# Rescheduling of the second half's index spreads, one-hot builds, look-ups and cross indices, with the index arithmetic rewritten

A Trainium2 kernel in raw Bass, reviewed for correctness before it was run.

## The reference

~~~python
import numpy as np
import jax
import jax.numpy as jnp
def _softmax(x, axis=-1):
    return jax.nn.softmax(x, axis=axis)
def _gelu(x):
    return jax.nn.gelu(x, approximate=True)
def _silu(x):
    return jax.nn.silu(x)
def _sigmoid(x):
    return jax.nn.sigmoid(x)
def _layernorm(x, axis=-1, eps=1e-05):
    m = jnp.mean(x, axis=axis, keepdims=True)
    v = jnp.var(x, axis=axis, keepdims=True)
    return (x - m) / jnp.sqrt(v + eps)
def _scatter_add(tgt, idx, src, axis=0):
    return tgt.at[idx].add(src)
def _segment_sum(src, seg, n):
    return jax.ops.segment_sum(src, seg, n)
kernel_name = 'mk_rec_standalone_d1_rec_r8_69416d'
def setup_inputs(seed: int=0):
    np.random.seed(seed)
    _w = jnp.asarray
    def _rec_inputs():
        import jax
        import jax.numpy as jnp
        _rk = jax.random.key(seed)
        r_dense = -0.00338568 + 1.0005 * jax.random.normal(jax.random.fold_in(_rk, 1), (2048, 13), jnp.float32)
        r_s0 = jax.random.randint(jax.random.fold_in(_rk, 2), (2048,), 13, 999973, jnp.int32)
        r_s1 = jax.random.randint(jax.random.fold_in(_rk, 3), (2048,), 17, 199980, jnp.int32)
        r_s2 = jax.random.randint(jax.random.fold_in(_rk, 4), (2048,), 9, 99996, jnp.int32)
        r_s3 = jax.random.randint(jax.random.fold_in(_rk, 5), (2048,), 0, 375, jnp.int32)
        r_s4 = jax.random.randint(jax.random.fold_in(_rk, 6), (2048,), 0, 375, jnp.int32)
        r_s5 = jax.random.randint(jax.random.fold_in(_rk, 7), (2048,), 0, 1000, jnp.int32)
        r_s6 = jax.random.randint(jax.random.fold_in(_rk, 8), (2048,), 0, 500, jnp.int32)
        r_s7 = jax.random.randint(jax.random.fold_in(_rk, 9), (2048,), 0, 100, jnp.int32)
        return (r_dense, r_s0, r_s1, r_s2, r_s3, r_s4, r_s5, r_s6, r_s7)
    r_dense, r_s0, r_s1, r_s2, r_s3, r_s4, r_s5, r_s6, r_s7 = _rec_inputs()
    def _L0_rec_setup():
        import jax, jax.numpy as jnp
        import numpy as np
        B = 2048
        D = 64
        ND = 13
        VOCABS = [125000, 25000, 12500, 375, 375, 1000, 500, 100]
        H_IN = (len(VOCABS) + 1) * D
        key = jax.random.key(seed)
        ks = jax.random.split(key, 40)
        inp = {'dense': jax.random.normal(ks[0], (B, ND), jnp.float32)}
        for i, v in enumerate(VOCABS):
            inp[f's{i}'] = jax.random.randint(ks[1 + i], (B,), 0, v)
            inp[f'E{i}'] = jax.random.normal(ks[9 + i], (v, D), jnp.float32) * 0.01
            inp[f'w{i}'] = jax.random.normal(ks[17 + i], (v, 1), jnp.float32) * 0.01
        inp['wc0'] = jax.random.normal(ks[25], (VOCABS[3] * VOCABS[4], 1), jnp.float32) * 0.01
        inp['wc1'] = jax.random.normal(ks[26], (VOCABS[5] * VOCABS[6], 1), jnp.float32) * 0.01
        inp['Wd_deep'] = jax.random.normal(ks[27], (ND, D), jnp.float32) * 0.05
        inp['Wd_wide'] = jax.random.normal(ks[28], (ND, 1), jnp.float32) * 0.05
        inp['W1'] = jax.random.normal(ks[29], (H_IN, 512), jnp.float32) * 0.02
        inp['W2'] = jax.random.normal(ks[30], (512, 256), jnp.float32) * 0.02
        inp['W3'] = jax.random.normal(ks[31], (256, 1), jnp.float32) * 0.02
        inp['bias'] = jnp.zeros((1, 1), jnp.float32)
        return inp
    _L0_rec_all = _L0_rec_setup()
    _L0_rec_in = {k: v for k, v in _L0_rec_all.items() if k in ('E0', 'E1', 'E2', 'E3', 'E4', 'E5', 'E6', 'E7', 'w0', 'w1', 'w2', 'w3', 'w4', 'w5', 'w6', 'w7', 'wc0', 'wc1', 'Wd_deep', 'Wd_wide', 'W1', 'W2', 'W3', 'bias')}
    del _L0_rec_all
    return {'r_dense': r_dense, 'r_s0': r_s0, 'r_s1': r_s1, 'r_s2': r_s2, 'r_s3': r_s3, 'r_s4': r_s4, 'r_s5': r_s5, 'r_s6': r_s6, 'r_s7': r_s7, 'L0_rec_E0': _L0_rec_in['E0'], 'L0_rec_E1': _L0_rec_in['E1'], 'L0_rec_E2': _L0_rec_in['E2'], 'L0_rec_E3': _L0_rec_in['E3'], 'L0_rec_E4': _L0_rec_in['E4'], 'L0_rec_E5': _L0_rec_in['E5'], 'L0_rec_E6': _L0_rec_in['E6'], 'L0_rec_E7': _L0_rec_in['E7'], 'L0_rec_w0': _L0_rec_in['w0'], 'L0_rec_w1': _L0_rec_in['w1'], 'L0_rec_w2': _L0_rec_in['w2'], 'L0_rec_w3': _L0_rec_in['w3'], 'L0_rec_w4': _L0_rec_in['w4'], 'L0_rec_w5': _L0_rec_in['w5'], 'L0_rec_w6': _L0_rec_in['w6'], 'L0_rec_w7': _L0_rec_in['w7'], 'L0_rec_wc0': _L0_rec_in['wc0'], 'L0_rec_wc1': _L0_rec_in['wc1'], 'L0_rec_Wd_deep': _L0_rec_in['Wd_deep'], 'L0_rec_Wd_wide': _L0_rec_in['Wd_wide'], 'L0_rec_W1': _L0_rec_in['W1'], 'L0_rec_W2': _L0_rec_in['W2'], 'L0_rec_W3': _L0_rec_in['W3'], 'L0_rec_bias': _L0_rec_in['bias']}
def reference(r_dense, r_s0, r_s1, r_s2, r_s3, r_s4, r_s5, r_s6, r_s7, L0_rec_E0, L0_rec_E1, L0_rec_E2, L0_rec_E3, L0_rec_E4, L0_rec_E5, L0_rec_E6, L0_rec_E7, L0_rec_w0, L0_rec_w1, L0_rec_w2, L0_rec_w3, L0_rec_w4, L0_rec_w5, L0_rec_w6, L0_rec_w7, L0_rec_wc0, L0_rec_wc1, L0_rec_Wd_deep, L0_rec_Wd_wide, L0_rec_W1, L0_rec_W2, L0_rec_W3, L0_rec_bias):
    import jax
    import jax.numpy as jnp
    def _L0_rec_ref(dense, s0, s1, s2, s3, s4, s5, s6, s7, E0, E1, E2, E3, E4, E5, E6, E7, w0, w1, w2, w3, w4, w5, w6, w7, wc0, wc1, Wd_deep, Wd_wide, W1, W2, W3, bias):
        import jax, jax.numpy as jnp
        import numpy as np
        B = 2048
        D = 64
        ND = 13
        VOCABS = [125000, 25000, 12500, 375, 375, 1000, 500, 100]
        H_IN = (len(VOCABS) + 1) * D
        S = [s0, s1, s2, s3, s4, s5, s6, s7]
        E = [E0, E1, E2, E3, E4, E5, E6, E7]
        w = [w0, w1, w2, w3, w4, w5, w6, w7]
        wide = dense @ Wd_wide
        for si, wi in zip(S, w):
            wide = wide + wi[si]
        wide = wide + wc0[S[3] * VOCABS[4] + S[4]]
        wide = wide + wc1[S[5] * VOCABS[6] + S[6]]
        deep_in = jnp.concatenate([dense @ Wd_deep] + [Ei[si] for Ei, si in zip(E, S)], axis=1)
        h = jax.nn.relu(deep_in @ W1)
        h = jax.nn.relu(h @ W2)
        deep = h @ W3
        return bias + deep + wide
    y = _L0_rec_ref(r_dense, r_s0, r_s1, r_s2, r_s3, r_s4, r_s5, r_s6, r_s7, L0_rec_E0, L0_rec_E1, L0_rec_E2, L0_rec_E3, L0_rec_E4, L0_rec_E5, L0_rec_E6, L0_rec_E7, L0_rec_w0, L0_rec_w1, L0_rec_w2, L0_rec_w3, L0_rec_w4, L0_rec_w5, L0_rec_w6, L0_rec_w7, L0_rec_wc0, L0_rec_wc1, L0_rec_Wd_deep, L0_rec_Wd_wide, L0_rec_W1, L0_rec_W2, L0_rec_W3, L0_rec_bias)
    return y
_drawn_inputs = setup_inputs
def setup_inputs(seed=0):
    import zlib
    import numpy as np
    out = dict(_drawn_inputs(seed))
    spreads = {}
    factors = {'L0_rec_E0': 8.0,
     'L0_rec_E1': 8.0,
     'L0_rec_E2': 8.0,
     'L0_rec_E3': 8.0,
     'L0_rec_E4': 8.0,
     'L0_rec_E5': 8.0,
     'L0_rec_E6': 8.0,
     'L0_rec_E7': 8.0,
     'L0_rec_Wd_deep': 7.114,
     'L0_rec_W1': 5.509,
     'L0_rec_W2': 5.635,
     'L0_rec_W3': 5.254,
     'L0_rec_w0': 22.994,
     'L0_rec_w1': 7.08,
     'L0_rec_w2': 8.0,
     'L0_rec_w3': 8.0,
     'L0_rec_w4': 8.0,
     'L0_rec_w5': 8.0,
     'L0_rec_w6': 8.0,
     'L0_rec_w7': 8.0,
     'L0_rec_wc0': 8.0,
     'L0_rec_wc1': 8.0}
    for name, (base, spread) in spreads.items():
        noise = np.random.default_rng([zlib.crc32(name.encode()), seed]).standard_normal(out[name].shape)
        drawn = base * np.exp(spread * noise) if base else spread * noise
        out[name] = jnp.asarray(drawn.astype(out[name].dtype))
    for name, factor in factors.items():
        out[name] = (out[name] * factor).astype(out[name].dtype)
    return out
~~~

## The kernel before

This version passed the check below.

~~~python
import numpy as np
import concourse.bass as bass
from concourse import mybir
from contextlib import ExitStack
P = 128
BATCH = 2048
D = 64
ND = 13
VOCABS = [125000, 25000, 12500, 375, 375, 1000, 500, 100]
H1, H2 = 512, 256
GATHERED = [0, 1, 2, 5]
LOOKED_UP = [3, 4, 6, 7]
FIELDS = GATHERED + LOOKED_UP
NG, NL, NF = len(GATHERED), len(LOOKED_UP), len(FIELDS)
ROW = D + 1
CROSSES = [(3, 4), (5, 6)]
NX = len(CROSSES)
SPLIT = 3
TILES = BATCH // P
BLOCK = 512
BT = BLOCK // P
BLOCKS = BATCH // BLOCK
PAIR = 2 * BLOCK
PT = 2 * BT
CHUNKS = [-(-VOCABS[f] // P) for f in LOOKED_UP]
CHUNK0 = [sum(CHUNKS[:i]) for i in range(NL)]
NCH = sum(CHUNKS)
GROUPS = [[0, 1], [2, 3]]
NGR = len(GROUPS)
UNITS = NGR * PT
BUILT = [c + n for c, n in zip(CHUNK0, CHUNKS)]
LOOK_BANKS = 3
SPREADS = NL * 2
KB = NF * D // P
TURN_ORDER = [2, 0, 3, 1]
M1, M2 = H1 // P, H2 // P
TURNS = M1 + M2
NROWS = SPLIT * SPLIT * ND
DFOLD = 8
WDENSE_AFTER, FIRST_TURN_AFTER = [10, 12], 12
MERGED = 10
WARM_UP = 8
ONEHOT_SLOTS = [range(0, 3), range(3, 6), range(6, 8), range(8, 11)]
LOOK_SLOTS = [range(0, 0)] * 2 + [range(0, 2), range(2, 4), range(4, 7), range(7, 10), range(10, 12), range(12, 14),
                                  range(14, 16)]
def slot(slots, n):
    return slots[n] if n < len(slots) else range(0)
WDENSE_AFTER, FIRST_TURN_AFTER = [10, 12], 12
MERGED = 10
WARM_UP = 8
SPREAD_SLOTS = [range(0, 3), range(3, 6), range(6, 8)]
ONEHOT_SLOTS = [range(0, 0), range(0, 3), range(3, 6), range(6, 8), range(8, 11)]
LOOK_SLOTS = [range(0, 0)] * 3 + [range(0, 3), range(3, 6), range(6, 9), range(9, 12), range(12, 14),
                                  range(14, 16)]
def slot(slots, n):
    return slots[n] if n < len(slots) else range(0)
def program(nc, index, dense_t, big, small, wc, wd_deep_t, wd_wide, w1, w2, w3, bias, out):
    f32, bf16, f16, i32 = mybir.dt.float32, mybir.dt.bfloat16, mybir.dt.float16, mybir.dt.int32
    f32r = mybir.dt.float32r
    ALU, ACT, AX = mybir.AluOpType, mybir.ActivationFunctionType, mybir.AxisListType
    dense_dram = nc.dram_tensor("dense_dram", (SPLIT, ND, BATCH), bf16, kind="Internal").ap()
    with ExitStack() as ctx:
        def sb(name, shape, dt):
            return ctx.enter_context(nc.sbuf_tensor(name, shape, dt))
        def pb(name, shape):
            return ctx.enter_context(nc.psum_tensor(name, shape, f32))
        def sem(name):
            return ctx.enter_context(nc.semaphore(name))
        idx_raw = sb("idx_raw", [P, NF, TILES], i32)
        idx_f = sb("idx_f", [P, NF + NX, TILES], f32)
        idx_wrap = sb("idx_wrap", [P, NF + NX, TILES], f32)
        idx_sum = sb("idx_sum", [P, NF + NX, TILES], f32)
        vocab = sb("vocab", [P, NF + NX, TILES], f32)
        vocab_last = sb("vocab_last", [P, NF + NX, TILES], f32)
        idx_gather = sb("idx_gather", [P, NG, TILES], i32)
        idx_cross = sb("idx_cross", [P, NX, TILES], i32)
        idx_look = sb("idx_look", [P, NL, TILES], f16)
        idx_bc = sb("idx_bc", [P, NL, PAIR], f16)
        zero = sb("zero", [P, P], f32)
        zero16 = sb("zero16", [P, BLOCK], bf16)
        ident = sb("ident", [P, P], f32)
        ident16 = sb("ident16", [P, P], f16)
        row_id = sb("row_id", [P, max(CHUNKS)], f32)
        table = sb("table", [P, NCH, ROW], f32)
        table_parts = sb("table_parts", [P, NCH, SPLIT, ROW], bf16)
        onehot = sb("onehot", [P, NCH, PAIR], bf16)
        dense_sb = sb("dense_sb", [ND * DFOLD, BATCH // DFOLD], f32)
        dense_parts = sb("dense_parts", [ND * DFOLD, SPLIT, BATCH // DFOLD], bf16)
        dense_stack = sb("dense_stack", [NROWS, BATCH], bf16)
        wd_sb = sb("wd_sb", [D, ND], f32)
        wd_rep = sb("wd_rep", [D, SPLIT * SPLIT, ND], f32)
        take_rest = sb("take_rest", [NROWS, SPLIT - 1], f32)
        w1d_sb = sb("w1d_sb", [D, H1], f32)
        wdense = sb("wdense", [NROWS, H1 + 1], f32)
        wdense_parts = sb("wdense_parts", [NROWS, SPLIT - 1, H1 + 1], bf16)
        wdense_stack = sb("wdense_stack", [NROWS, H1 + 1], bf16)
        w1_sb = sb("w1_sb", [P, KB, H1], f32)
        w1_hi = sb("w1_hi", [P, KB, H1], f32r)
        w1_lo = sb("w1_lo", [P, KB, H1], f32r)
        w2_sb = sb("w2_sb", [P, M1, H2], f32)
        w2_hi = sb("w2_hi", [P, M1, H2], f32r)
        w2_lo = sb("w2_lo", [P, M1, H2], f32r)
        w3_sb = sb("w3_sb", [P, M2], f32)
        bias_sb = sb("bias_sb", [P, 1], f32)
        x = sb("x", [P, TILES, NF * ROW], f32)
        xt_hi = [sb(f"xt_hi{h}", [P, KB, BLOCK], f32r) for h in range(2)]
        xt_lo = [sb(f"xt_lo{h}", [P, KB, BLOCK], f32r) for h in range(2)]
        h1_hi = sb("h1_hi", [P, M1, BLOCK], f32r)
        h1_lo = sb("h1_lo", [P, M1, BLOCK], f32r)
        h2 = sb("h2", [P, M2, BLOCK], f32)
        h2_first = sb("h2_first", [P, BLOCK], f32)
        h2_w3 = sb("h2_w3", [P, BLOCK], f32)
        ones = sb("ones", [P, 1], f32)
        wide = sb("wide", [P, TILES], f32)
        cross = sb("cross", [P, NX, TILES], f32)
        cross_sum = sb("cross_sum", [P, TILES], f32)
        wide_sum = sb("wide_sum", [P, TILES], f32)
        result = sb("result", [P, TILES], f32)
        look_ps = [pb(f"look_ps{k}", [P, BLOCK]) for k in range(LOOK_BANKS)]
        tr_ps = [pb(f"tr_ps{k}", [P, BLOCK]) for k in range(2)]
        mm_ps = [pb(f"mm_ps{k}", [P, BLOCK]) for k in range(2)]
        deep_ps = pb("deep_ps", [P, 2, TILES])
        index_loaded = sem("index_loaded")
        table_loaded = [sem(f"table_loaded{k}") for k in range(2)]
        dense_loaded = sem("dense_loaded")
        wd_loaded = sem("wd_loaded")
        wide_weight_loaded = sem("wide_weight_loaded")
        wd_replicated = sem("wd_replicated")
        take_rest_ready = sem("take_rest_ready")
        ones_ready = sem("ones_ready")
        w1_loaded = sem("w1_loaded")
        w2_loaded = sem("w2_loaded")
        w3_loaded = sem("w3_loaded")
        bias_loaded = sem("bias_loaded")
        zero_ready = sem("zero_ready")
        warm_up_ready = sem("warm_up_ready")
        ident_ready = sem("ident_ready")
        row_id_ready = sem("row_id_ready")
        vocab_ready = sem("vocab_ready")
        index_ready = sem("index_ready")
        index_spread = sem("index_spread")
        index_copied = sem("index_copied")
        wdense_done = sem("wdense_done")
        wdense_copied = sem("wdense_copied")
        table_a_rounded = sem("table_a_rounded")
        table_first_ready = sem("table_first_ready")
        table_rounded, table_rest, table_last = sem("table_rounded"), sem("table_rest"), sem("table_last")
        dense_rounded, dense_rest, dense_last = sem("dense_rounded"), sem("dense_rest"), sem("dense_last")
        wdense_rounded, wdense_rest, wdense_last = sem("wdense_rounded"), sem("wdense_rest"), sem("wdense_last")
        dense_stored = sem("dense_stored")
        dense_stacked = sem("dense_stacked")
        w1_high = sem("w1_high")
        w1_low = sem("w1_low")
        w2_high = sem("w2_high")
        w2_low = sem("w2_low")
        rows_gathered = [[sem(f"rows_gathered{b}_{k}") for k in range(NG // 2)] for b in range(BLOCKS)]
        cross_gathered = sem("cross_gathered")
        onehot_ready = sem("onehot_ready")
        looked_up = sem("looked_up")
        rows_copied = sem("rows_copied")
        rows_summed = sem("rows_summed")
        turned = sem("turned")
        turned_high = sem("turned_high")
        turned_low = sem("turned_low")
        layer_done = sem("layer_done")
        layer1_low = sem("layer1_low")
        layer_high = sem("layer_high")
        dense_wide_done = sem("dense_wide_done")
        h2_used = sem("h2_used")
        h2_summed = sem("h2_summed")
        deep_done = sem("deep_done")
        wide_ready = sem("wide_ready")
        vector_step = sem("vector_step")
        result_ready = sem("result_ready")
        result_stored = sem("result_stored")
        CA = CHUNK0[GROUPS[0][-1]] + CHUNKS[GROUPS[0][-1]]
        table_a, table_a_parts = table[:, 0:CA], [table_parts[:, 0:CA, i, :] for i in range(SPLIT)]
        table_b, table_b_parts = table[:, CA:], [table_parts[:, CA:, i, :] for i in range(SPLIT)]
        dense_in, dense_in_parts = dense_sb[:], [dense_parts[:, i, :] for i in range(SPLIT)]
        def unit(n):
            return n // PT, n % PT
        def halves(b, m):
            return (0, 1) if (b, m) == (BLOCKS - 1, M2 - 1) else (None,)
        def samples(half):
            return slice(0, BLOCK) if half is None else slice(half * BLOCK // 2, (half + 1) * BLOCK // 2)
        def result_bank(n, half=None):
            return tr_ps[0] if half == 1 else mm_ps[n % 2]
        def merged(pair, n):
            return pair == 0 and n < MERGED
        def written(pair, n):
            kind = merged(pair, n)
            count = sum(merged(p, i) == kind for p in range(pair + 1) for i in range(UNITS if p < pair else n + 1))
            return (rows_copied if kind else rows_summed), count
        def turns_after(b, m):
            return [(), (0,), (1,), (), (2,), (3,)][m] if b + 1 < BLOCKS else ()
        def spread_bank(pair, n):
            return (look_ps + tr_ps + mm_ps + tr_ps)[n] if pair == 0 else look_ps[(UNITS + n) % LOOK_BANKS]
        block = ctx.enter_context(nc.Block())
        @block.sync
        def _(sp):
            sp.dma_start(idx_raw[:], index).then_inc(index_loaded, 16)
            sp.dma_start(table[:, 0:CA], small[:, 0:CA]).then_inc(table_loaded[0], 16)
            sp.dma_start(table[:, CA:], small[:, CA:]).then_inc(table_loaded[1], 16)
            sp.dma_start(wd_sb[:], wd_deep_t).then_inc(wd_loaded, 16)
            sp.dma_start(w1d_sb[:], w1[0:D, :]).then_inc(wd_loaded, 16)
            sp.dma_start(dense_sb[:], dense_t.rearrange("k (b n) -> (k b) n", b=DFOLD)).then_inc(dense_loaded, 16)
            sp.dma_start(w1_sb[:], w1[D:, :].rearrange("(k p) n -> p k n", p=P)).then_inc(w1_loaded, 16)
            sp.dma_start(w2_sb[:], w2.rearrange("(k p) n -> p k n", p=P)).then_inc(w2_loaded, 16)
            for r in range(0, NROWS, ND):
                sp.dma_start(wdense[r:r + ND, H1:H1 + 1], wd_wide).then_inc(wide_weight_loaded, 16)
            sp.dma_start(w3_sb[:], w3).then_inc(w3_loaded, 16)
            sp.dma_start(bias_sb[:], bias.to_broadcast([P, 1])).then_inc(bias_loaded, 16)
            sp.wait_ge(dense_last, 1)
            sp.dma_start(dense_dram.rearrange("s k (b n) -> (k b) s n", b=DFOLD), dense_parts[:])\
              .then_inc(dense_stored, 16)
            sp.wait_ge(dense_stored, 16)
            for b in range(SPLIT):
                r = b * SPLIT * ND
                sp.dma_start(dense_stack[r:r + SPLIT * ND, :], dense_dram.rearrange("s k n -> (s k) n"))\
                  .then_inc(dense_stacked, 16)
            sp.wait_ge(result_ready, 1)
            sp.dma_start(out, result[:]).then_inc(result_stored, 16)
            sp.wait_ge(result_stored, 16)
        @block.gpsimd
        def _(pool):
            nc.gpsimd.memset(zero[:], 0.0).then_inc(zero_ready, 1)
            nc.gpsimd.iota(row_id[:], pattern=[[P, max(CHUNKS)]], base=0, channel_multiplier=1,
                           allow_small_or_imprecise_dtypes=True).then_inc(row_id_ready, 1)
            pool.wait_ge(zero_ready, 1)
            for m in (ident16, ident):
                nc.gpsimd.affine_select(out=m[:], in_=zero[:], compare_op=ALU.not_equal, fill=1.0, base=0,
                                        pattern=[[-1, P]], channel_multiplier=1).then_inc(ident_ready, 1)
            nc.gpsimd.memset(ones[:], 1.0).then_inc(ones_ready, 1)
            pool.wait_ge(index_ready, 2)
            for b in range(BLOCKS):
                for pair in range(NG // 2):
                    for t in range(b * BT, (b + 1) * BT):
                        for g in (2 * pair, 2 * pair + 1):
                            nc.gpsimd.indirect_dma_start(
                                out=x[:, t, g * ROW:(g + 1) * ROW], out_offset=None, in_=big[g],
                                in_offset=bass.IndirectOffsetOnAxis(ap=idx_gather[:, g, t:t + 1], axis=0),
                            ).then_inc(rows_gathered[b][pair], 16)
            pool.wait_ge(index_ready, 3)
            for c in range(NX):
                for t in range(TILES):
                    nc.gpsimd.indirect_dma_start(
                        out=cross[:, c, t:t + 1], out_offset=None, in_=wc[c],
                        in_offset=bass.IndirectOffsetOnAxis(ap=idx_cross[:, c, t:t + 1], axis=0),
                    ).then_inc(cross_gathered, 16)
        @block.scalar
        def _(act):
            def copy_spread(pair, n):
                i, h = n // 2, n % 2
                act.wait_ge(index_spread, pair * SPREADS + n + 1)
                if pair and h == 0:
                    act.wait_ge(onehot_ready, BUILT[i])
                nc.scalar.copy(idx_bc[:, i, h * BLOCK:(h + 1) * BLOCK], spread_bank(pair, n)[:])\
                    .then_inc(index_copied, 1)
            def turned_hi(b, q):
                n = b * KB + q
                act.wait_ge(turned, n + 1)
                nc.scalar.copy(xt_hi[b % 2][:, TURN_ORDER[q], :], tr_ps[n % 2][:]).then_inc(turned_high, 1)
            def relu(n, dst, half=None):
                act.wait_ge(layer_done, n + 1 + (half == 1))
                s = samples(half)
                nc.scalar.activation(dst[:, s], result_bank(n, half)[:, s], ACT.Relu).then_inc(layer_high, 1)
            def weight_high(q):
                g = TURN_ORDER[q]
                nc.scalar.copy(w1_hi[:, g, :], w1_sb[:, g, :]).then_inc(w1_high, 1)
            def copy_rows(n):
                k, t = unit(n)
                lo, hi = (NG + GROUPS[k][0]) * ROW, (NG + GROUPS[k][-1] + 1) * ROW
                act.wait_ge(looked_up, n + 1)
                nc.scalar.copy(x[:, t, lo:hi], look_ps[n % LOOK_BANKS][:, 0:hi - lo]).then_inc(rows_copied, 1)
            act.wait_ge(table_loaded[0], 16)
            nc.scalar.copy(table_a_parts[0], table_a).then_inc(table_a_rounded, 1)
            for n in range(4):
                copy_spread(0, n)
            act.wait_ge(table_loaded[1], 16)
            nc.scalar.copy(table_b_parts[0], table_b).then_inc(table_rounded, 1)
            for n in range(4, SPREADS):
                copy_spread(0, n)
            act.wait_ge(wd_loaded, 32)
            nc.scalar.copy(wd_rep[:], wd_sb[:].unsqueeze(1).to_broadcast([D, SPLIT * SPLIT, ND]))\
                .then_inc(wd_replicated, 1)
            act.wait_ge(table_rest, 1)
            nc.scalar.copy(table_b_parts[1], table_b).then_inc(table_rounded, 1)
            copy_rows(0)
            copy_rows(1)
            act.wait_ge(dense_loaded, 16)
            nc.scalar.copy(dense_in_parts[0], dense_in).then_inc(dense_rounded, 1)
            act.wait_ge(w1_loaded, 16)
            weight_high(0)
            copy_rows(2)
            copy_rows(3)
            act.wait_ge(dense_rest, 1)
            nc.scalar.copy(dense_in_parts[1], dense_in).then_inc(dense_rounded, 1)
            copy_rows(4)
            copy_rows(5)
            weight_high(1)
            act.wait_ge(wdense_done, 1)
            nc.scalar.copy(wdense[:, 0:H1], mm_ps[1][0:NROWS, :]).then_inc(wdense_copied, 1)
            act.wait_ge(wdense_copied, 1)
            act.wait_ge(wide_weight_loaded, 16 * SPLIT * SPLIT)
            copy_rows(6)
            copy_rows(7)
            nc.scalar.copy(wdense_parts[:, 0, :], wdense[:]).then_inc(wdense_rounded, 1)
            for n in range(PT, MERGED):
                copy_rows(n)
            act.wait_ge(wdense_rest, 1)
            nc.scalar.copy(wdense_parts[:, 1, :], wdense[:]).then_inc(wdense_rounded, 1)
            turned_hi(0, 0)
            weight_high(2)
            turned_hi(0, 1)
            weight_high(3)
            copy_spread(1, 0)
            turned_hi(0, 2)
            copy_spread(1, 1)
            copy_spread(1, 2)
            turned_hi(0, 3)
            for n in range(3, SPREADS):
                copy_spread(1, n)
            act.wait_ge(w2_loaded, 16)
            nc.scalar.copy(w2_hi[:], w2_sb[:]).then_inc(w2_high, 1)
            for b in range(BLOCKS):
                for m in range(M1):
                    n = b * TURNS + m
                    relu(n, h1_hi[:, m, :])
                    for g in turns_after(b, m):
                        turned_hi(b + 1, g)
                for m in range(M2):
                    if b > 0:
                        act.wait_ge(h2_used, (b - 1) * M2 + m + 1)
                    for half in halves(b, m):
                        relu(b * TURNS + M1 + m, h2[:, m, :], half)
                    for g in turns_after(b, M1 + m):
                        turned_hi(b + 1, g)
        @block.vector
        def _(dve):
            steps = [0]
            def step(ins):
                steps[0] += 1
                ins.then_inc(vector_step, 1)
                dve.wait_ge(vector_step, steps[0])
            nc.vector.memset(zero16[:], 0.0).then_inc(warm_up_ready, 1)
            sizes = [VOCABS[f] for f in FIELDS] + [VOCABS[a] * VOCABS[b] for a, b in CROSSES]
            for k, v in enumerate(sizes):
                nc.vector.memset(vocab[:, k, :], float(v)).then_inc(vocab_ready, 1)
                nc.vector.memset(vocab_last[:, k, :], float(v - 1)).then_inc(vocab_ready, 1)
            dve.wait_ge(index_loaded, 16)
            step(nc.vector.tensor_copy(idx_f[:, 0:NF, :], idx_raw[:]))
            for c, (a, b) in enumerate(CROSSES):
                ins = nc.vector.scalar_tensor_tensor(
                    out=idx_f[:, NF + c, :], in0=idx_f[:, FIELDS.index(a), :], scalar=float(VOCABS[b]),
                    in1=idx_f[:, FIELDS.index(b), :], op0=ALU.mult, op1=ALU.add)
            step(ins)
            dve.wait_ge(vocab_ready, 2 * len(sizes))
            step(nc.vector.scalar_tensor_tensor(out=idx_wrap[:], in0=idx_f[:], scalar=0.0, in1=vocab[:],
                                                op0=ALU.is_lt, op1=ALU.mult))
            step(nc.vector.tensor_tensor(idx_sum[:], idx_wrap[:], idx_f[:], ALU.add))
            for dst, lo, hi in ((idx_look, NG, NF), (idx_gather, 0, NG), (idx_cross, NF, NF + NX)):
                nc.vector.scalar_tensor_tensor(out=dst[:], in0=idx_sum[:, lo:hi], scalar=0.0,
                                               in1=vocab_last[:, lo:hi], op0=ALU.max, op1=ALU.min)\
                    .then_inc(index_ready, 1)
            def build_onehot(pair, chunks):
                for c in chunks:
                    i = max(k for k in range(NL) if CHUNK0[k] <= c)
                    if c == CHUNK0[i]:
                        dve.wait_ge(index_copied, pair * SPREADS + 2 * i + 2)
                    nc.vector.tensor_scalar(
                        onehot[:, c, :], idx_bc[:, i, :], row_id[:, c - CHUNK0[i]:c - CHUNK0[i] + 1],
                        None, ALU.is_equal).then_inc(onehot_ready, 1)
            def weight_low(dst, src, hi, ready, count, done):
                dve.wait_ge(ready, count)
                nc.vector.tensor_tensor(dst, src, hi.bitcast(f32), ALU.subtract).then_inc(done, 1)
            def w1_low_part(q):
                g = TURN_ORDER[q]
                weight_low(w1_lo[:, g, :], w1_sb[:, g, :], w1_hi[:, g, :], w1_high, q + 1, w1_low)
            def sum_parts(pair, n):
                k, t = unit(n)
                group = GROUPS[k]
                dve.wait_ge(looked_up, pair * UNITS + n + 1)
                nc.vector.tensor_reduce(
                    x[:, pair * PT + t, (NG + group[0]) * ROW:(NG + group[-1] + 1) * ROW]
                    .rearrange("p (f n) -> p f n", n=ROW),
                    look_ps[n % LOOK_BANKS][:, 0:len(group) * SPLIT * ROW]
                    .rearrange("p (f c n) -> p f n c", c=SPLIT, n=ROW), AX.X, ALU.add,
                ).then_inc(rows_summed, 1)
            def turned_lo(b, q):
                n, g = b * KB + q, TURN_ORDER[q]
                dve.wait_ge(turned_high, n + 1)
                nc.vector.tensor_tensor(xt_lo[b % 2][:, g, :], tr_ps[n % 2][:], xt_hi[b % 2][:, g, :].bitcast(f32),
                                        ALU.subtract).then_inc(turned_low, 1)
            def relu_lo(b, m):
                n = b * TURNS + m
                dve.wait_ge(layer_high, n + 1)
                nc.vector.scalar_tensor_tensor(out=h1_lo[:, m, :], in0=mm_ps[n % 2][:], scalar=0.0,
                                               in1=h1_hi[:, m, :].bitcast(f32), op0=ALU.max,
                                               op1=ALU.subtract).then_inc(layer1_low, 1)
            def beside(n):
                build, sums = list(slot(ONEHOT_SLOTS, n)), list(slot(LOOK_SLOTS, n))
                for k in range(max(len(build), len(sums))):
                    for q in sums[k:k + 1]:
                        sum_parts(1, q)
                    build_onehot(1, build[k:k + 1])
            def weigh(b):
                if b == 0:
                    dve.wait_ge(w3_loaded, 16)
                dve.wait_ge(layer_high, b * TURNS + M1 + 1)
                nc.vector.tensor_scalar(h2_first[:], h2[:, 0, :], w3_sb[:, 0:1], None, ALU.mult).then_inc(h2_used, 1)
                dve.wait_ge(h2_used, b * M2 + 1)
                if b > 0:
                    dve.wait_ge(deep_done, b)
                for half in halves(b, 1):
                    dve.wait_ge(layer_high, b * TURNS + M1 + 2 + (half == 1))
                    s = samples(half)
                    nc.vector.scalar_tensor_tensor(out=h2_w3[:, s], in0=h2[:, 1, s], scalar=w3_sb[:, 1:2],
                                                   in1=h2_first[:, s], op0=ALU.mult, op1=ALU.add)\
                        .then_inc(h2_used, 1)
            dve.wait_ge(table_a_rounded, 1)
            step(nc.vector.tensor_tensor(table_a, table_a, table_a_parts[0], ALU.subtract))
            step(nc.vector.tensor_copy(table_a_parts[1], table_a))
            nc.vector.tensor_tensor(table_a_parts[2], table_a, table_a_parts[1], ALU.subtract)\
                .then_inc(table_first_ready, 1)
            dve.wait_ge(row_id_ready, 1)
            build_onehot(0, range(0, CA))
            dve.wait_ge(table_rounded, 1)
            nc.vector.tensor_tensor(table_b, table_b, table_b_parts[0], ALU.subtract).then_inc(table_rest, 1)
            build_onehot(0, range(CA, NCH))
            for part in range(1, SPLIT):
                nc.vector.tensor_scalar(take_rest[:, part - 1:part], row_id[0:NROWS, 0:1], float(part * SPLIT * ND), -1.0,
                                        ALU.is_ge, ALU.mult).then_inc(take_rest_ready, 1)
            dve.wait_ge(table_rounded, 2)
            dve.wait_ge(table_rest, 1)
            nc.vector.tensor_tensor(table_b_parts[2], table_b, table_b_parts[1], ALU.subtract).then_inc(table_last, 1)
            dve.wait_ge(dense_rounded, 1)
            nc.vector.tensor_tensor(dense_in, dense_in, dense_in_parts[0], ALU.subtract).then_inc(dense_rest, 1)
            w1_low_part(0)
            dve.wait_ge(dense_rounded, 2)
            dve.wait_ge(dense_rest, 1)
            nc.vector.tensor_tensor(dense_in_parts[2], dense_in, dense_in_parts[1], ALU.subtract).then_inc(dense_last, 1)
            w1_low_part(1)
            for n in range(MERGED, UNITS):
                sum_parts(0, n)
                if n == WDENSE_AFTER[0]:
                    dve.wait_ge(wdense_rounded, 1)
                    dve.wait_ge(take_rest_ready, SPLIT - 1)
                    nc.vector.scalar_tensor_tensor(out=wdense[:], in0=wdense_parts[:, 0, :],
                                                   scalar=take_rest[:, 0:1], in1=wdense[:],
                                                   op0=ALU.mult, op1=ALU.add).then_inc(wdense_rest, 1)
                if n == WDENSE_AFTER[1]:
                    dve.wait_ge(wdense_rounded, 2)
                    dve.wait_ge(wdense_rest, 1)
                    nc.vector.scalar_tensor_tensor(out=wdense_stack[:], in0=wdense_parts[:, 1, :],
                                                   scalar=take_rest[:, 1:2], in1=wdense[:],
                                                   op0=ALU.mult, op1=ALU.add).then_inc(wdense_last, 1)
                if n == FIRST_TURN_AFTER + 1:
                    turned_lo(0, 0)
            turned_lo(0, 1)
            w1_low_part(2)
            turned_lo(0, 2)
            w1_low_part(3)
            turned_lo(0, 3)
            for b in range(BLOCKS):
                for m in range(M1):
                    n = b * TURNS + m
                    relu_lo(b, m)
                    if n == 1:
                        weight_low(w2_lo[:], w2_sb[:], w2_hi[:], w2_high, 1, w2_low)
                    beside(n)
                    if m == 0 and b > 0:
                        weigh(b - 1)
                    for g in turns_after(b, m):
                        turned_lo(b + 1, g)
                for m in range(M2):
                    beside(b * TURNS + M1 + m)
                    for g in turns_after(b, M1 + m):
                        turned_lo(b + 1, g)
            for b in range(BLOCKS):
                for k in range(NG // 2):
                    dve.wait_ge(rows_gathered[b][k], 16 * 2 * BT)
            for pair, n in ((0, MERGED - 1), (1, UNITS - 1)):
                dve.wait_ge(*written(pair, n))
            nc.vector.tensor_reduce(
                wide[:], x[:].rearrange("p t (g n) -> p t g n", n=2 * ROW)[:, :, :, 0:2 * ROW:2 * ROW - 1],
                AX.XY, ALU.add).then_inc(wide_ready, 1)
            dve.wait_ge(wide_ready, 1)
            dve.wait_ge(dense_wide_done, 1)
            step(nc.vector.tensor_tensor(wide[:], wide[:], deep_ps[:, 1, :], ALU.add))
            weigh(BLOCKS - 1)
            dve.wait_ge(cross_gathered, 16 * NX * TILES)
            step(nc.vector.tensor_tensor(cross_sum[:], cross[:, 0, :], cross[:, 1, :], ALU.add))
            dve.wait_ge(bias_loaded, 16)
            step(nc.vector.scalar_tensor_tensor(out=wide_sum[:], in0=cross_sum[:], scalar=bias_sb[:, 0:1],
                                                in1=wide[:], op0=ALU.add, op1=ALU.add))
            dve.wait_ge(deep_done, BLOCKS + 1)
            nc.vector.tensor_tensor(result[:], wide_sum[:], deep_ps[:, 0, :], ALU.add).then_inc(result_ready, 1)
        @block.tensor
        def _(pe):
            def spread_index(pair, n):
                i, h = n // 2, n % 2
                bank = spread_bank(pair, n)
                if pair == 0:
                    before = [k for k in range(n) if spread_bank(0, k) is bank]
                    if before:
                        pe.wait_ge(index_copied, before[-1] + 1)
                elif n >= LOOK_BANKS:
                    pe.wait_ge(index_copied, pair * SPREADS + n - LOOK_BANKS + 1)
                else:
                    pe.wait_ge(*written(0, UNITS - LOOK_BANKS + n))
                for s in range(BT):
                    t = pair * PT + h * BT + s
                    last = nc.tensor.matmul(bank[:, s * P:(s + 1) * P],
                                            idx_look[:, i, t:t + 1].to_broadcast([P, P]), ident16[:],
                                            start=True, stop=True)
                last.then_inc(index_spread, 1)
            def look_up(pair, n):
                k, t = unit(n)
                if n == PT and pair == 0:
                    pe.wait_ge(table_last, 1)
                if n >= LOOK_BANKS:
                    pe.wait_ge(*written(pair, n - LOOK_BANKS))
                else:
                    pe.wait_ge(index_copied, n + 1 if pair == 0 else 2 * SPREADS)
                group = GROUPS[k]
                for i in group:
                    if t == 0:
                        pe.wait_ge(onehot_ready, pair * NCH + BUILT[i])
                    rows = table_parts[:, CHUNK0[i]:CHUNK0[i] + CHUNKS[i], :, :]
                    if merged(pair, n):
                        at = (i - group[0]) * ROW
                        passes = [(c, rows[:, c, p, :]) for c in range(CHUNKS[i]) for p in range(SPLIT)]
                    else:
                        at = (i - group[0]) * SPLIT * ROW
                        passes = [(c, rows[:, c, :, :].rearrange("p c n -> p (c n)")) for c in range(CHUNKS[i])]
                    for q, (c, part) in enumerate(passes):
                        last = nc.tensor.matmul(look_ps[n % LOOK_BANKS][:, at:at + part.shape[-1]],
                                                onehot[:, CHUNK0[i] + c, t * P:(t + 1) * P], part,
                                                start=q == 0, stop=q == len(passes) - 1)
                last.then_inc(looked_up, 1)
            def turn(b, q):
                n, g = b * KB + q, TURN_ORDER[q]
                if g < NG // 2:
                    pe.wait_ge(rows_gathered[b][g], 16 * 2 * BT)
                else:
                    pe.wait_ge(*written(b // 2, (g - NG // 2 + 1) * PT - 1))
                if n >= 2:
                    pe.wait_ge(turned_low, n - 1)
                else:
                    pe.wait_ge(index_copied, SPREADS)
                for s in range(BT):
                    last = nc.tensor.transpose(tr_ps[n % 2][:, s * P:(s + 1) * P],
                                               x[:, b * BT + s, 2 * g * ROW + 1:2 * g * ROW + 1 + 2 * D], ident[:])
                last.then_inc(turned, 1)
            def wait_bank(n):
                if n >= 2:
                    pe.wait_ge(layer_high, n - 1)
                    b, m = (n - 2) // TURNS, (n - 2) % TURNS
                    if m < M1:
                        pe.wait_ge(layer1_low, b * M1 + m + 1)
            def product(dst, w_hi, w_lo, a_hi, a_lo, start, stop):
                nc.tensor.matmul(dst, w_hi, a_hi, start=start, stop=False)
                nc.tensor.matmul(dst, w_hi, a_lo, start=False, stop=False)
                return nc.tensor.matmul(dst, w_lo, a_hi, start=False, stop=stop)
            def layer1(b, m, blocks=range(KB)):
                n = b * TURNS + m
                if 0 in blocks:
                    wait_bank(n)
                    nc.tensor.matmul(mm_ps[n % 2][:], wdense_stack[:, m * P:(m + 1) * P],
                                     dense_stack[:, b * BLOCK:(b + 1) * BLOCK], start=True, stop=False)
                c = slice(m * P, (m + 1) * P)
                for q in blocks:
                    g = TURN_ORDER[q]
                    if b == 0 and m == 0:
                        pe.wait_ge(w1_low, q + 1)
                    if m == 0:
                        pe.wait_ge(turned_low, b * KB + q + 1)
                    last = product(mm_ps[n % 2][:], w1_hi[:, g, c], w1_lo[:, g, c], xt_hi[b % 2][:, g, :],
                                   xt_lo[b % 2][:, g, :], False, q == KB - 1)
                if KB - 1 in blocks:
                    last.then_inc(layer_done, 1)
            def layer2(b, m, half=None):
                n = b * TURNS + M1 + m
                if half != 1:
                    wait_bank(n)
                c, s = slice(m * P, (m + 1) * P), samples(half)
                bank = result_bank(n, half)
                for k in range(M1):
                    if m == 0:
                        pe.wait_ge(layer1_low, b * M1 + k + 1)
                    last = product(bank[:, s], w2_hi[:, k, c], w2_lo[:, k, c], h1_hi[:, k, s],
                                   h1_lo[:, k, s], k == 0, k == M1 - 1)
                last.then_inc(layer_done, 1)
            def layer3(b, half=None):
                pe.wait_ge(h2_used, (b + 1) * M2 + (half == 1))
                if b == 0:
                    pe.wait_ge(ones_ready, 1)
                s = samples(half)
                for at in range(s.start, s.stop, P):
                    t = b * BT + at // P
                    last = nc.tensor.matmul(deep_ps[:, 0, t:t + 1], h2_w3[:, at:at + P], ones[:],
                                            start=True, stop=True)
                last.then_inc(deep_done, 1)
            pe.wait_ge(warm_up_ready, 1)
            for _ in range(WARM_UP):
                nc.tensor.matmul(mm_ps[1][:], zero16[:, 0:P], zero16[:], start=True, stop=True)
            pe.wait_ge(ident_ready, 2)
            pe.wait_ge(index_ready, 1)
            for n in range(SPREADS):
                spread_index(0, n)
            pe.wait_ge(table_first_ready, 1)
            for n in range(UNITS):
                look_up(0, n)
                if n == FIRST_TURN_AFTER:
                    turn(0, 0)
                if n == UNITS - 1:
                    turn(0, 1)
                if n == 1:
                    pe.wait_ge(wd_replicated, 1)
                    pe.wait_ge(index_copied, 7)
                    nc.tensor.matmul(mm_ps[1][0:NROWS, :], wd_rep[:].rearrange("p r k -> p (r k)"), w1d_sb[:],
                                     start=True, stop=True).then_inc(wdense_done, 1)
            pe.wait_ge(wdense_last, 1)
            pe.wait_ge(dense_stacked, 16 * SPLIT)
            layer1(0, 0, range(0, 1))
            spread_index(1, 0)
            turn(0, 2)
            layer1(0, 1, range(0, 1))
            spread_index(1, 1)
            layer1(0, 0, range(1, 2))
            spread_index(1, 2)
            layer1(0, 1, range(1, 2))
            for t in range(TILES):
                last = nc.tensor.matmul(deep_ps[:, 1, t:t + 1], dense_stack[:, t * P:(t + 1) * P],
                                        wdense_stack[:, H1:H1 + 1], start=True, stop=True)
            last.then_inc(dense_wide_done, 1)
            turn(0, 3)
            layer1(0, 0, range(2, 3))
            spread_index(1, 3)
            spread_index(1, 4)
            layer1(0, 1, range(2, 3))
            for n in range(5, SPREADS):
                spread_index(1, n)
            for b in range(BLOCKS):
                for m in range(M1):
                    n = b * TURNS + m
                    layer1(b, m, range(KB - 1, KB) if n < 2 else range(KB))
                    if m == 1 and b > 0:
                        layer3(b - 1)
                    for k in slot(LOOK_SLOTS, n):
                        look_up(1, k)
                    for g in turns_after(b, m):
                        turn(b + 1, g)
                if b == 0:
                    pe.wait_ge(w2_low, 1)
                for m in range(M2):
                    for half in halves(b, m):
                        layer2(b, m, half)
                    for k in slot(LOOK_SLOTS, b * TURNS + M1 + m):
                        look_up(1, k)
                    for q in turns_after(b, M1 + m):
                        turn(b + 1, q)
            for half in range(2):
                layer3(BLOCKS - 1, half)
def kernel(**inputs):
    import concourse.bacc as bacc
    from concourse.bass_utils import run_bass_kernel_spmd
    a = {k: np.ascontiguousarray(v) for k, v in inputs.items()}
    table = {}
    for k, f in enumerate(FIELDS):
        row = [a[f"L0_rec_w{f}"], a[f"L0_rec_E{f}"]]
        table[f] = np.concatenate(row if k % 2 == 0 else row[::-1], axis=1)
    index = np.stack([a[f"r_s{f}"].reshape(TILES, P) for f in FIELDS])
    small = np.concatenate([np.pad(table[f], ((0, -VOCABS[f] % P), (0, 0))) for f in LOOKED_UP])
    w1 = a["L0_rec_W1"].reshape(1 + NF, D, H1)[[0] + [1 + f for f in FIELDS]].reshape(-1, H1)
    arrays = {
        "index": index.transpose(2, 0, 1),
        "dense_t": a["r_dense"].T,
        "small": small.reshape(NCH, P, ROW).transpose(1, 0, 2),
        "wd_deep_t": a["L0_rec_Wd_deep"].T,
        "wd_wide": a["L0_rec_Wd_wide"],
        "w1": w1,
        "w2": a["L0_rec_W2"],
        "w3": a["L0_rec_W3"].reshape(M2, P).T,
        "bias": a["L0_rec_bias"],
    }
    for f in GATHERED:
        arrays[f"rows{f}"] = table[f]
    for c in range(NX):
        arrays[f"wc{c}"] = a[f"L0_rec_wc{c}"]
    arrays = {f"in_{k}_dram": np.ascontiguousarray(v) for k, v in arrays.items()}
    nc = bacc.Bacc("TRN2", target_bir_lowering=False, num_devices=1)
    ap = {k: nc.dram_tensor(k, v.shape, mybir.dt.from_np(v.dtype), kind="ExternalInput").ap()
          for k, v in arrays.items()}
    out = nc.dram_tensor("out_dram", (P, TILES), mybir.dt.float32, kind="ExternalOutput").ap()
    def one(name):
        return ap[f"in_{name}_dram"]
    program(nc, one("index"), one("dense_t"), [one(f"rows{f}") for f in GATHERED], one("small"),
            [one(f"wc{c}") for c in range(NX)], one("wd_deep_t"), one("wd_wide"), one("w1"), one("w2"),
            one("w3"), one("bias"), out)
    r = run_bass_kernel_spmd(nc, [arrays], core_ids=[0])
    return np.ascontiguousarray(r.results[0]["out_dram"].T).reshape(BATCH, 1)
~~~

## The change

The change shortens the start of the kernel and fills idle engine time later. The index arithmetic reads the int32 indices directly, without a float copy first. Cross indices move out of the start-up path, and each consumer gets its own ready semaphore. The last three index spreads of the second half move into the first layer-1 steps, the first one-hot chunks and the W2 low part come before the main loop, and the look-ups start one step earlier.

~~~diff
--- before.py
+++ after.py
@@ -38,20 +38,13 @@
 NROWS = SPLIT * SPLIT * ND
 DFOLD = 8
 WDENSE_AFTER, FIRST_TURN_AFTER = [10, 12], 12
 MERGED = 10
-WARM_UP = 8
-ONEHOT_SLOTS = [range(0, 3), range(3, 6), range(6, 8), range(8, 11)]
+WARM_UP = 6
+SPREAD_SLOTS = [range(5, 7), range(7, 8)]
+ONEHOT_FIRST = range(0, 3)
+ONEHOT_SLOTS = [range(0, 0), range(3, 6), range(6, 9), range(9, 11)]
 LOOK_SLOTS = [range(0, 0)] * 2 + [range(0, 2), range(2, 4), range(4, 7), range(7, 10), range(10, 12), range(12, 14),
-                                  range(14, 16)]
-def slot(slots, n):
-    return slots[n] if n < len(slots) else range(0)
-WDENSE_AFTER, FIRST_TURN_AFTER = [10, 12], 12
-MERGED = 10
-WARM_UP = 8
-SPREAD_SLOTS = [range(0, 3), range(3, 6), range(6, 8)]
-ONEHOT_SLOTS = [range(0, 0), range(0, 3), range(3, 6), range(6, 8), range(8, 11)]
-LOOK_SLOTS = [range(0, 0)] * 3 + [range(0, 3), range(3, 6), range(6, 9), range(9, 12), range(12, 14),
                                   range(14, 16)]
 def slot(slots, n):
     return slots[n] if n < len(slots) else range(0)
 def program(nc, index, dense_t, big, small, wc, wd_deep_t, wd_wide, w1, w2, w3, bias, out):
@@ -66,9 +59,9 @@
             return ctx.enter_context(nc.psum_tensor(name, shape, f32))
         def sem(name):
             return ctx.enter_context(nc.semaphore(name))
         idx_raw = sb("idx_raw", [P, NF, TILES], i32)
-        idx_f = sb("idx_f", [P, NF + NX, TILES], f32)
+        idx_pair = sb("idx_pair", [P, NX, TILES], f32)
         idx_wrap = sb("idx_wrap", [P, NF + NX, TILES], f32)
         idx_sum = sb("idx_sum", [P, NF + NX, TILES], f32)
         vocab = sb("vocab", [P, NF + NX, TILES], f32)
         vocab_last = sb("vocab_last", [P, NF + NX, TILES], f32)
@@ -136,9 +129,11 @@
         warm_up_ready = sem("warm_up_ready")
         ident_ready = sem("ident_ready")
         row_id_ready = sem("row_id_ready")
         vocab_ready = sem("vocab_ready")
-        index_ready = sem("index_ready")
+        look_index_ready = sem("look_index_ready")
+        gather_index_ready = sem("gather_index_ready")
+        cross_index_ready = sem("cross_index_ready")
         index_spread = sem("index_spread")
         index_copied = sem("index_copied")
         wdense_done = sem("wdense_done")
         wdense_copied = sem("wdense_copied")
@@ -230,18 +225,18 @@
             for m in (ident16, ident):
                 nc.gpsimd.affine_select(out=m[:], in_=zero[:], compare_op=ALU.not_equal, fill=1.0, base=0,
                                         pattern=[[-1, P]], channel_multiplier=1).then_inc(ident_ready, 1)
             nc.gpsimd.memset(ones[:], 1.0).then_inc(ones_ready, 1)
-            pool.wait_ge(index_ready, 2)
+            pool.wait_ge(gather_index_ready, 1)
             for b in range(BLOCKS):
                 for pair in range(NG // 2):
                     for t in range(b * BT, (b + 1) * BT):
                         for g in (2 * pair, 2 * pair + 1):
                             nc.gpsimd.indirect_dma_start(
                                 out=x[:, t, g * ROW:(g + 1) * ROW], out_offset=None, in_=big[g],
                                 in_offset=bass.IndirectOffsetOnAxis(ap=idx_gather[:, g, t:t + 1], axis=0),
                             ).then_inc(rows_gathered[b][pair], 16)
-            pool.wait_ge(index_ready, 3)
+            pool.wait_ge(cross_index_ready, 1)
             for c in range(NX):
                 for t in range(TILES):
                     nc.gpsimd.indirect_dma_start(
                         out=cross[:, c, t:t + 1], out_offset=None, in_=wc[c],
@@ -316,17 +311,19 @@
             copy_spread(1, 0)
             turned_hi(0, 2)
             copy_spread(1, 1)
             copy_spread(1, 2)
-            turned_hi(0, 3)
-            for n in range(3, SPREADS):
-                copy_spread(1, n)
             act.wait_ge(w2_loaded, 16)
             nc.scalar.copy(w2_hi[:], w2_sb[:]).then_inc(w2_high, 1)
+            turned_hi(0, 3)
+            copy_spread(1, 3)
+            copy_spread(1, 4)
             for b in range(BLOCKS):
                 for m in range(M1):
                     n = b * TURNS + m
                     relu(n, h1_hi[:, m, :])
+                    for k in slot(SPREAD_SLOTS, n):
+                        copy_spread(1, k)
                     for g in turns_after(b, m):
                         turned_hi(b + 1, g)
                 for m in range(M2):
                     if b > 0:
@@ -346,23 +343,20 @@
             sizes = [VOCABS[f] for f in FIELDS] + [VOCABS[a] * VOCABS[b] for a, b in CROSSES]
             for k, v in enumerate(sizes):
                 nc.vector.memset(vocab[:, k, :], float(v)).then_inc(vocab_ready, 1)
                 nc.vector.memset(vocab_last[:, k, :], float(v - 1)).then_inc(vocab_ready, 1)
+            def index_sum(src, lo, hi):
+                step(nc.vector.scalar_tensor_tensor(out=idx_wrap[:, lo:hi], in0=src, scalar=0.0,
+                                                    in1=vocab[:, lo:hi], op0=ALU.is_lt, op1=ALU.mult))
+                step(nc.vector.tensor_tensor(idx_sum[:, lo:hi], idx_wrap[:, lo:hi], src, ALU.add))
+            def index_clip(dst, lo, hi, ready):
+                nc.vector.scalar_tensor_tensor(out=dst[:], in0=idx_sum[:, lo:hi], scalar=0.0,
+                                               in1=vocab_last[:, lo:hi], op0=ALU.max, op1=ALU.min).then_inc(ready, 1)
             dve.wait_ge(index_loaded, 16)
-            step(nc.vector.tensor_copy(idx_f[:, 0:NF, :], idx_raw[:]))
-            for c, (a, b) in enumerate(CROSSES):
-                ins = nc.vector.scalar_tensor_tensor(
-                    out=idx_f[:, NF + c, :], in0=idx_f[:, FIELDS.index(a), :], scalar=float(VOCABS[b]),
-                    in1=idx_f[:, FIELDS.index(b), :], op0=ALU.mult, op1=ALU.add)
-            step(ins)
             dve.wait_ge(vocab_ready, 2 * len(sizes))
-            step(nc.vector.scalar_tensor_tensor(out=idx_wrap[:], in0=idx_f[:], scalar=0.0, in1=vocab[:],
-                                                op0=ALU.is_lt, op1=ALU.mult))
-            step(nc.vector.tensor_tensor(idx_sum[:], idx_wrap[:], idx_f[:], ALU.add))
-            for dst, lo, hi in ((idx_look, NG, NF), (idx_gather, 0, NG), (idx_cross, NF, NF + NX)):
-                nc.vector.scalar_tensor_tensor(out=dst[:], in0=idx_sum[:, lo:hi], scalar=0.0,
-                                               in1=vocab_last[:, lo:hi], op0=ALU.max, op1=ALU.min)\
-                    .then_inc(index_ready, 1)
+            index_sum(idx_raw[:], 0, NF)
+            index_clip(idx_look, NG, NF, look_index_ready)
+            index_clip(idx_gather, 0, NG, gather_index_ready)
             def build_onehot(pair, chunks):
                 for c in chunks:
                     i = max(k for k in range(NL) if CHUNK0[k] <= c)
                     if c == CHUNK0[i]:
@@ -460,14 +454,21 @@
             w1_low_part(2)
             turned_lo(0, 2)
             w1_low_part(3)
             turned_lo(0, 3)
+            for c, (a, b) in enumerate(CROSSES):
+                ins = nc.vector.scalar_tensor_tensor(
+                    out=idx_pair[:, c, :], in0=idx_raw[:, FIELDS.index(a), :], scalar=float(VOCABS[b]),
+                    in1=idx_raw[:, FIELDS.index(b), :], op0=ALU.mult, op1=ALU.add)
+            step(ins)
+            index_sum(idx_pair[:], NF, NF + NX)
+            index_clip(idx_cross, NF, NF + NX, cross_index_ready)
+            weight_low(w2_lo[:], w2_sb[:], w2_hi[:], w2_high, 1, w2_low)
+            build_onehot(1, ONEHOT_FIRST)
             for b in range(BLOCKS):
                 for m in range(M1):
                     n = b * TURNS + m
                     relu_lo(b, m)
-                    if n == 1:
-                        weight_low(w2_lo[:], w2_sb[:], w2_hi[:], w2_high, 1, w2_low)
                     beside(n)
                     if m == 0 and b > 0:
                         weigh(b - 1)
                     for g in turns_after(b, m):
@@ -604,9 +605,9 @@
             pe.wait_ge(warm_up_ready, 1)
             for _ in range(WARM_UP):
                 nc.tensor.matmul(mm_ps[1][:], zero16[:, 0:P], zero16[:], start=True, stop=True)
             pe.wait_ge(ident_ready, 2)
-            pe.wait_ge(index_ready, 1)
+            pe.wait_ge(look_index_ready, 1)
             for n in range(SPREADS):
                 spread_index(0, n)
             pe.wait_ge(table_first_ready, 1)
             for n in range(UNITS):
@@ -638,16 +639,16 @@
             layer1(0, 0, range(2, 3))
             spread_index(1, 3)
             spread_index(1, 4)
             layer1(0, 1, range(2, 3))
-            for n in range(5, SPREADS):
-                spread_index(1, n)
             for b in range(BLOCKS):
                 for m in range(M1):
                     n = b * TURNS + m
                     layer1(b, m, range(KB - 1, KB) if n < 2 else range(KB))
                     if m == 1 and b > 0:
                         layer3(b - 1)
+                    for k in slot(SPREAD_SLOTS, n):
+                        spread_index(1, k)
                     for k in slot(LOOK_SLOTS, n):
                         look_up(1, k)
                     for g in turns_after(b, m):
                         turn(b + 1, g)
~~~

## The check

The check is the build for the chip, then a run in the instruction-level simulator with its race detector on. The run must end, and the outputs must be finite and agree with the reference within bounds. The ways it can end:

A. it passes
B. a data race: two accesses to the same memory (SBUF, PSUM or DRAM) that nothing orders, a PSUM bank conflict among them
C. a semaphore race: a wait that different increments can meet, or an increment or clear that is not ordered with a wait and can change what the wait sees
D. deadlock or hang: instructions wait on each other for ever, whether the build finds the cycle, the simulator stops, or the run times out
E. NaN or inf turns up in an output or on the way
F. wrong values: finite, but they differ from the reference by more than the check allows
G. a read of memory that was never written or still holds another tile's data, or an access out of bounds
H. the build refuses the kernel: no space, an operand or instruction that the hardware rules do not allow, or a check of the builder such as low-precision accumulation
I. the chip stops the program with an error

## The review, before the run

**Deadlock (highest risk).** Look-ups now start at n=2 rather than n=3, while some spreads come later. Spreads 5 and 6 sit at n=0 and spread 7 at n=1 on both PE and ACT.
- Before the loop, PE issues `turn(0, 3)`, then `spread_index(1, 3)` and `(1, 4)`. ACT runs `turned_hi(0, 3)`, then copies 3 and 4, so the orders agree.
- `spread_index(1, n)` for n>=3 waits for `index_copied` >= 8+n-2. That is 9 and 10 for spreads 3 and 4, and 11, 12 and 13 for 5, 6 and 7. The last is met by `copy_spread(1, 4)`, which ACT issues before its loop.
- `look_up(1, 0)` at n=2 needs `index_copied` 16. ACT reaches it at n=1, after `relu(1)`, which needs only PE's n=1 product.
- DVE's `build_onehot(1, ONEHOT_FIRST)` needs `index_copied` 10. Copies 0 and 1 stand before `turned_hi(0, 3)` on ACT. The moved `weight_low` of W2 needs `w2_high`, which ACT also raises before `turned_hi(0, 3)`.

**One-hot counts.** The first half gives 11. The early build gives 14, n=1 gives 17, n=2 gives 20 and n=3 gives 22, so all 11 chunks are built once.
- `look_up(1, 0)` wants 14 and 17; both are there after DVE's n=1.
- `look_up(1, 8)` at n=5 wants 21 and 22, complete at n=3.
- The per-field waits in the builds are 10, 12, 14 and 16, all reached by ACT's n=1 step.

**Look-ups against sums.** The slots at n=2..8 cover 0..15 once, and PE and DVE share the list. A look-up k>=3 waits for sum k-3, which always lies in an earlier slot: 3 at n=3 needs sum 0 from n=2, 6 at n=4 needs sum 3 from n=3, 9 at n=5 needs sum 6, and 15 at n=8 needs sum 12 from n=7. `turn(2, 0)` at n=7 needs sum 7 (n=5). `turn(2, 2)` at n=10 needs sum 15 (n=8).

**Buffer reuse.**
- `onehot` chunks 0..2 are overwritten before the loop. DVE has already passed `sum_parts(0, 15)`, whose `looked_up` 16 wait follows every first-half read.
- `idx_bc` is overwritten only after `act.wait_ge(onehot_ready, BUILT[i])`.
- Second-half spreads use `look_ps` banks 1,2,0,1,2,0,1,2. Each waits for the copy three earlier, or for sums 13, 14 and 15. Look-ups 0..2 wait for all copies, so no bank is written while read. `start=True` clears bits only in its own bank and quadrants, by the Trainium skill's PSUM page, so open layer-1 sums in `mm_ps` survive.
- `w2_lo` is written once, and PE still waits for `w2_low`.

**Split index semaphores.** Each of the three gets one increment and is waited on at 1. No use of `index_ready` or `idx_f` remains. `cross_index_ready` now comes after `turned_lo(0, 3)`, which needs `rows_gathered[0][1]`. Pool issues all 64 row gathers before its cross wait, so there is no circle.

**Index arithmetic (least trusted place).** `scalar_tensor_tensor` and `tensor_tensor` now mix int32 `idx_raw` with float32 operands. The Trainium skill's VectorE page says integer operands are converted to fp32, exact below 2^24. The largest values are 999972 among raw indices, and 999*500+499 = 499999 among crosses. The old kernel already mixed bf16 with float32 inputs and wrote int32 outputs. A builder restriction on int32 input beside float32 is the only remaining doubt.

Slices match: `[P, 8, 16]` for fields, `[P, 2, 16]` for crosses. `step` orders `idx_wrap` before `idx_sum` before the clip. The first cross write lacks its own step, but it precedes the stepped second one on the same engine, as before.

**Uninitialised reads.** All 20 `vocab_ready` increments are awaited before first use, and every `idx_cross` column is written before its gather. `WARM_UP` only changes the count of discarded zero products. SBUF use falls, and two more semaphores fit easily.

Chances: A 93%, B 2%, C 1%, D 1%, E 0.3%, F 0.7%, G 0.5%, H 1%, I 0.5%.

Forecast: A.

## The result

The version passed the check.

## An earlier try

An earlier version of this change failed with a data race:

~~~text
PsumBankConflict: PSUM bank conflict (core 0): PE WRITE(look_ps1) and the earlier Activation READ(look_ps1) both use PSUM bank 1, partitions 0-31, and nothing orders them: the earlier instruction is Activation instruction #40 and engine PE is only synchronized with Activation instructions through #39. Two engines may not access one 2048-byte PSUM bank within the same 32-partition quadrant at the same time, reads included and whether or not their bytes overlap (here partitions 0-127 on Activation and 0-127 on PE): the bank is one single-ported RAM per partition and the hardware does not arbitrate. On trn2 the NEFF runs to completion and NRT reports TRAINIUM_NC_ERROR_TYPE_PSUM_COLLISION (NRT_EXEC_COMPLETED_WITH_ERR, code 1004), a colliding read can return corrupted data and a colliding Activation or DVE write is mostly dropped; measured for every pairing of a PE write, an Activation read or write and a DVE read or write in one block, clean across quadrants and across banks. Order the two with a semaphore wait, or put them on different banks. (neuron-cc's scheduler fences such pairs, in a pass concourse does not run; Tile serializes the accesses to each PSUM bank.)
[cut]
~~~

From that version to this one:

~~~diff
--- before.py
+++ after.py
@@ -44,15 +44,6 @@
 ONEHOT_FIRST = range(0, 3)
 ONEHOT_SLOTS = [range(0, 0), range(3, 6), range(6, 9), range(9, 11)]
 LOOK_SLOTS = [range(0, 0)] * 2 + [range(0, 2), range(2, 4), range(4, 7), range(7, 10), range(10, 12), range(12, 14),
-                                  range(14, 16)]
-def slot(slots, n):
-    return slots[n] if n < len(slots) else range(0)
-WDENSE_AFTER, FIRST_TURN_AFTER = [10, 12], 12
-MERGED = 10
-WARM_UP = 6
-SPREAD_SLOTS = [range(0, 3), range(3, 6), range(6, 8)]
-ONEHOT_SLOTS = [range(0, 0), range(0, 3), range(3, 6), range(6, 8), range(8, 11)]
-LOOK_SLOTS = [range(0, 0)] * 3 + [range(0, 3), range(3, 6), range(6, 9), range(9, 12), range(12, 14),
                                   range(14, 16)]
 def slot(slots, n):
     return slots[n] if n < len(slots) else range(0)
~~~

## Why

The version passed the check with the race detector on. An earlier try failed, and its only difference is a second block of constants that bound `SPREAD_SLOTS`, `ONEHOT_SLOTS` and `LOOK_SLOTS` again.

**Spreads against copies, on `look_ps`.** In the earlier try the later binding took effect, so `SPREAD_SLOTS` began with `range(0, 3)`. The code had already issued second-half spreads 0 to 4 before the loop, so step n=0 issued `spread_index(1, 0)` a second time.
- Its bank is `look_ps[(UNITS + n) % LOOK_BANKS]` = `look_ps[16 % 3]` = `look_ps1`.
- For n < 3 its only wait is `pe.wait_ge(*written(0, UNITS - LOOK_BANKS + n))`, that is, sum 13, which had long been met. The last user of that bank was by then spread 3, which ACT reads in `copy_spread(1, 3)`.
- Counting ACT's copies and activations in code order from 1, `turned_hi(0, 3)` is 39 and `copy_spread(1, 3)` is 40. PE's wait on `turned_low` 4 in the last block of `layer1(0, 0)` orders it after 39 and no further.
- This matches the report: a PE write of `look_ps1`, an ACT read #40, and synchronization through #39. The count assumes that numbering starts at 1 and that waits take no number. With that base, #40 does read `look_ps1`.

In the passing version spreads 0 to 4 are followed by 5 and 6 at n=0 and 7 at n=1. Spread n >= 3 waits for `pair * SPREADS + n - LOOK_BANKS + 1`, which is 9 to 13. That is the copy of spread n-3, the bank's previous user. The argument relies on each n being issued once and in order.

**Look-ups after spreads.** `look_up(1, 0)` at n=2 waits for `2 * SPREADS` = 16 copies. PE issues spread 7 at n=1, and ACT copies it at n=1 after `relu(1)`, so the wait can be met. If the slot for spread 7 moved to n=3, spread 7 would stand after that look-up in PE's order. PE would then wait for a copy of a spread it had not issued, which is a deadlock (not run).

**One-hot chunks.** `ONEHOT_FIRST` raises `onehot_ready` from 11 to 14. The slots then raise it to 17, 20 and 22, and `look_up` waits for 14, 17, 21 and 22. Rewriting chunks 0 to 2 before the loop is safe because DVE has passed `sum_parts(0, 15)`, which waits for `looked_up` 16. The shadowing block would also have rebuilt chunks 0 to 2 and made the counts run ahead of the data. The reported conflict stands before that, and no run shows the consequence (not run).

**Index semaphores.** `look_index_ready`, `gather_index_ready` and `cross_index_ready` each get one increment and are waited on at 1. Under the old shared counter the order of the clips carried the meaning. The names now carry it, and the cross clip comes late. Pool waits for it only after all its row gathers, and of the row gathers DVE's path to it needs only those of the first block.

**Index arithmetic.** The int32 `idx_raw` now feeds DVE directly beside float32 operands. The largest value is 999972, well below 2^24. The pass shows that the builder accepts the mix and that the outputs agree.

The evidence does not isolate the other parts of the change. No run removes a single wait, so the need for each of them is argued from the code alone.

## On a chip

The simulator pass does not show that the chip's float32r rounding in the high and low weight parts gives the same accuracy, nor that the new schedule is faster; nothing shown settles either. For the int32 inputs on DVE, the Trainium skill's page "VectorE: DVE Perf Modes" says that integer operands are converted to fp32 and are exact only below 2^24, which the values here respect.

## The review in hindsight

The forecast was right. The deciding step was the tracing of spreads and copies by number: "Second-half spreads use `look_ps` banks 1,2,0,1,2,0,1,2. Each waits for the copy three earlier, or for sums 13, 14 and 15." Together with the waits of 9 to 13 and the places of spreads 3 to 7, this answers the hazard that the earlier try hit on `look_ps1`, given the premise named below.

The counts of `onehot_ready` (14, 17, 20, 22) and of the sums were also done with numbers and hold.

One premise was left unstated: the waits for sums 13 to 15 protect spreads 0 to 2 as the first second-half users of their banks, not when one of them is issued again later. The review could have said that the pre-loop calls 0 to 4 plus `SPREAD_SLOTS` 5 to 7 cover 0 to 7 once, as it did for the one-hot chunks and the look-ups. It also did not remark that the old file bound `ONEHOT_SLOTS` and `LOOK_SLOTS` twice and that the change leaves one binding of each slot list. The absence of the second block is the whole difference from the failing try.

## What to carry to other kernels

When a schedule is held in lists of loop slots, check that the calls before the loop and the lists together issue each number exactly once and in order. A wait computed from an item's number may already be met when that condition fails: here a repeated spread 0 passed an old, already met wait, and nothing ordered its write after ACT's read of the same bank. In a script with module constants, find the last binding of each name before tracing, because a leftover block further down silently replaces the new lists.
